# A change to a kernel

A Trainium2 kernel in raw Bass for eight cores. Each change is traced through the code before it is run; then its result is given, and at the end why.

## The inputs

The reference program's inputs, by name, type and shape, before any split over the cores:

~~~text
L0_attn_hidden_states: float32 [8, 512, 128]
L0_attn_Wq: float32 [128, 128]
L0_attn_Wk: float32 [128, 128]
L0_attn_Wv: float32 [128, 128]
L0_attn_Wb: float32 [128, 4]
L0_attn_conv_w_q: float32 [128, 4]
L0_attn_conv_w_k: float32 [128, 4]
L0_attn_conv_w_v: float32 [128, 4]
L0_attn_fir_short_w: float32 [4, 32, 5]
L0_attn_fir_long_w: float32 [4, 32, 64]
L0_attn_mlp_w1: float32 [144, 128]
L0_attn_mlp_b1: float32 [128]
L0_attn_mlp_w2: float32 [128, 4]
L0_attn_mlp_b2: float32 [4]
L0_attn_logit_temp: float32 [1]
L0_attn_conv_res_logit: float32 [4]
L0_attn_rms_w: float32 [32]
L0_attn_Wo: float32 [128, 128]
L0_ffn_W_r: float32 [128, 128]
L0_ffn_W_k: float32 [128, 128]
L0_ffn_W_v: float32 [128, 128]
L0_ffn_mu_r: float32 [128]
L0_ffn_mu_k: float32 [128]
L1_attn_in_proj_w: float32 [512, 128]
L1_attn_conv1d_w: float32 [256, 1, 4]
L1_attn_conv1d_bias: float32 [256]
L1_attn_x_proj_w: float32 [96, 256]
L1_attn_dt_proj_w: float32 [256, 64]
L1_attn_dt_proj_b: float32 [256]
L1_attn_A_log: float32 [256, 16]
L1_attn_D: float32 [256]
L1_attn_conv1db_w: float32 [256, 1, 4]
L1_attn_conv1db_bias: float32 [256]
L1_attn_x_projb_w: float32 [96, 256]
L1_attn_dt_projb_w: float32 [256, 64]
L1_attn_dt_projb_b: float32 [256]
L1_attn_A_b_log: float32 [256, 16]
L1_attn_D_b: float32 [256]
L1_attn_out_proj_w: float32 [128, 256]
L1_attn_fft_conv_w: float32 [512, 512, 5]
L1_attn_fft_conv_b: float32 [512]
L1_ffn_integration_weight: float32 [128]
L1_ffn_mu: float32 [128]
L1_ffn_router_w1: float32 [128, 32]
L1_ffn_router_b1: float32 [32]
L1_ffn_router_w2: float32 [32, 8]
L1_ffn_router_b2: float32 [8]
L1_ffn_halt_w1: float32 [128, 32]
L1_ffn_halt_b1: float32 [32]
L1_ffn_halt_w2: float32 [32, 1]
L1_ffn_halt_b2: float32 [1]
L1_ffn_expert_w1: float32 [8, 256, 64]
L1_ffn_expert_b1: float32 [8, 64]
L1_ffn_expert_w2: float32 [8, 64, 384]
L1_ffn_expert_b2: float32 [8, 384]
L1_ffn_shared_w1: float32 [256, 64]
L1_ffn_shared_b1: float32 [64]
L1_ffn_shared_w2: float32 [64, 384]
L1_ffn_shared_b2: float32 [384]
L1_ffn_shared_weight: float32 []
L1_ffn_refine_w1: float32 [128, 256]
L1_ffn_refine_b1: float32 [256]
L1_ffn_refine_w2: float32 [256, 128]
L1_ffn_refine_b2: float32 [128]
~~~

## The kernel

This version passes the check below. Parts that the changes do not touch are left out, as marked.

~~~python
import concourse.bass as bass
from concourse import mybir
from contextlib import ExitStack
import numpy as np
F32 = mybir.dt.float32
BF16 = mybir.dt.bfloat16
ALU = mybir.AluOpType
ACT = mybir.ActivationFunctionType
AXX = mybir.AxisListType.X
B, L, D = 8, 512, 128
H, DK, CH = 4, 32, 32
NCH = L // CH
# ... lines 13 to 27 left out
def shape_tables():
# ... lines 29 to 31 left out
    t = {"ident": np.eye(128), "ones_mean": np.full((128, 128), 1 / 128), "head_ones": blk, "head_mean": blk / 32,
# ... lines 33 to 117 left out
class Mem:
# ... lines 119 to 146 left out
        self.ps = [ctx.enter_context(nc.psum_tensor(f"ps{i}", [128, 512], F32)) for i in range(8)]
# ... lines 148 to 150 left out
    def T(self, name):
        a, n = TAT[name]
        return self.t[:, a:a + n]
    def s(self, i):
        return self.work[:, i, :]
# ... lines 156 to 158 left out
class Half:
    def __init__(self, m, h):
        self.m, self.h_no, self.L, self.NT = m, h, L // 2, NT // 2
        self.cols = slice(self.L * h, self.L * h + self.L)
        self.ones, self.small, self.sel, self.W, self.T = m.ones, m.small, m.sel, m.W, m.T
        self.xd, self.hd = m.xd[:, self.cols], m.hd[:, self.cols]
        self.ps = [m.ps[4 * h + i % 4][:, 0:self.L] for i in range(8)]
    def s(self, i):
        return self.m.work[:, i, self.cols]
SM = {"temp": 0, "res": 1, "pconst": 5, "sw": 21, "omsw": 22, "A": 23, "one_mu_r": 87, "one_mu_k": 88}
COMPUTE = ("tensor", "vector", "scalar", "gpsimd")
def emit(eng, parts):
    due = [(next(p, None), i, p) for i, p in enumerate(parts)]
    due = [x for x in due if x[0] is not None]
    while due:
        _, i, p = due.pop(due.index(min(due, key=lambda x: x[:2])))
# ... lines 175 to 177 left out
class Stream:
# ... lines 179 to 181 left out
    def program(self, engine, eng, sems, met):
        for i, (start, (_, progs)) in enumerate(self.stages):
# ... lines 184 to 191 left out
            elif i and engine in progs:
# ... lines 193 to 204 left out
def run_block(nc, *streams):
    streams = [x if isinstance(x, Stream) else Stream((0, x)) for x in streams]
    with ExitStack() as st:
        sems = [stage_sems(nc, st, x, STAGE_SEMS) for x in streams]
        mets = [st.enter_context(nc.semaphore(f"stage_met_{i}")) for i in range(len(streams))]
        with nc.Block() as block:
            for engine, open_ in (("sync", block.sync), ("tensor", block.tensor), ("vector", block.vector),
                                  ("scalar", block.scalar), ("gpsimd", block.gpsimd)):
                if any(engine in progs for x in streams for _, (_, progs) in x.stages):
                    open_(lambda eng, engine=engine: emit(eng, [x.program(engine, eng, sems[i], mets[i]) for i, x in enumerate(streams)]))
# ... lines 215 to 217 left out
def ln_tensor(nc, pe, S, m, x, scr, banks, loaded=0):
# ... lines 219 to 275 left out
def constants(nc, m):
    prep, sm = prep_of(m), m.small
    AT = 45
    def vector(v, S):
# ... lines 280 to 283 left out
        for i, (w, mu, one_mu) in enumerate(((prep[:, 384:512], "mur", "one_mu_r"), (prep[:, 512:640], "muk", "one_mu_k"))):
# ... lines 285 to 297 left out
        link(nc.vector.tensor_copy(sm[:, 5:21], m.T("floor")))
# ... lines 299 to 326 left out
    def tensor(pe, S):
# ... lines 328 to 337 left out
        for b in range(4):
            for r in range(4):
                last = nc.tensor.matmul(m.ps[7][32 * r:32 * r + 32, 256 + 16 * b:272 + 16 * b], m.T("ident")[:, 32 * b:32 * b + 32], rates[:, :, :, r], start=True, stop=True)
        last.then_inc(S["decay_rows"], 1)
    def gpsimd(g, S):
        yield 0
        g.wait_ge(m.loads["tables"], 16)
        nc.gpsimd.tensor_copy(m.eye[:, 0:128], m.T("ident"))
        nc.gpsimd.tensor_copy(m.eye[:, 128:160], m.T("ident_st")).then_inc(m.marks["identities"], 1)
        nc.gpsimd.tensor_copy(m.sel[:, 0:8, :].rearrange("p q (r c) -> p (q r) c", c=32), m.T("ident_st").unsqueeze(2).to_broadcast([128, 32, 32]))
        nc.gpsimd.tensor_copy(m.sel[:, 8:16, :].rearrange("p n (e c) -> p (n e) c", e=2), m.T("ident")[:, 0:16].unsqueeze(2).to_broadcast([128, 16, 64]))
# ... lines 349 to 408 left out
def stream_stat(nc, m, what, s, first=0, end=L, start=False, stop=False):
    bank, row, src = {"mean": (MEAN_PS, 0, streams_of(m)[s]), "sq": (SQ_PS, 32, m.s(STREAM_SQ[s])), "abs": (ABS_PS, 64, m.s(STREAM_ABS[s]))}[what]
    return nc.tensor.matmul(m.ps[bank][row:row + 16, first:end], m.T("stat_sel")[:, 16 * s:16 * s + 16], src[:, first:end], start=start, stop=stop)
# ... lines 412 to 415 left out
def l0_inputs(nc, m, d):
# ... lines 417 to 429 left out
    def tap_weights(g, S):
# ... lines 431 to 433 left out
        for q in range(4):
            nc.gpsimd.tensor_tensor(stacked_taps(m)[:, q, 0:FIR_GROUPS, :], m.T("ident_st").unsqueeze(1).to_broadcast([128, FIR_GROUPS, 32]),
                                    weights[:, q, :].unsqueeze(2).to_broadcast([128, FIR_GROUPS, 32]), ALU.mult).then_inc(m.marks["tap_weights"], 1)
    def tensor(pe, S):
# ... lines 438 to 440 left out
        for i, p in enumerate((2, 0, 1)):
# ... lines 442 to 448 left out
        for i, slot in enumerate((0, 1)):
            pe.wait_ge(S["squares"], i + 1)
            nc.tensor.matmul(m.ps[1 + i][:, :], m.T("head_ones"), m.s(slot), start=True, stop=True).then_inc(S["norms"], 1)
# ... lines 452 to 455 left out
    def scalar(a, S):
        yield 0
        yield from ln_scalar(nc, a, S, m, (0, 1, 2), (0, 1))
        for i, p in enumerate((2, 0, 1)):
# ... lines 460 to 470 left out
        for i, slot in enumerate((RQ, RK)):
            a.wait_ge(S["norms"], i + 1)
            nc.scalar.activation(m.s(slot), m.ps[1 + i][:, :], ACT.Ln, bias=m.small[:, 121:122]).then_inc(S["logs"], 1)
        for i, slot in enumerate((RQ, RK)):
# ... lines 475 to 525 left out
def l0_delta(nc, m):
# ... lines 527 to 534 left out
    FL_STATS_AT = (13, 14)
# ... lines 536 to 540 left out
    gmask = lambda name: m.T(name).unsqueeze(1).to_broadcast([128, GRP, 32])
# ... lines 542 to 547 left out
    low, high = m.T("row_low")[:, 0:1], m.T("row_high")[:, 0:1]
    eye, eye_st = m.eye[:, 0:128], m.eye[:, 128:160].unsqueeze(1).to_broadcast([128, GRP, 32])
    def tensor(pe, S):
# ... lines 551 to 645 left out
        for n in range(1, NCH):
# ... lines 647 to 662 left out
            if n in FL_STATS_AT:
                pe.wait_ge(S["abs_sq"], 6)
                part = FL_STATS_AT.index(n)
                for what in ("mean", "sq", "abs"):
                    stream_stat(nc, m, what, 1, 256 * part, 256 * part + 256)
        hidden(nc, m, 3)
    def vector(v, S):
# ... lines 670 to 680 left out
        for i, s in enumerate(LEVELS):
# ... lines 682 to 792 left out
    def gpsimd(g_, S):
# ... lines 794 to 799 left out
        nc.gpsimd.tensor_tensor(ch(m.s(ATT_ST)), ch(m.s(ATT_ST)), st_over_chunks(m.T("causal_st")), ALU.mult).then_inc(S["attn"], 1)
# ... lines 801 to 811 left out
def l0_gate(nc, m):
# ... lines 813 to 821 left out
    def tensor(pe, S):
# ... lines 823 to 844 left out
        for t in range(NT):
            last = nc.tensor.transpose(m.ps[PROB_PS][0:16, 128 * t:128 * t + 128], pr[:, 16 * t:16 * t + 16], m.T("ident"))
# ... lines 847 to 849 left out
        for k in range(4):
            nc.tensor.matmul(m.ps[PB[k]][:, :], m.T("prob_sel")[0:16, 128 * k:128 * k + 128], m.s(PRT)[0:16, :], start=True, stop=True).then_inc(S["prob_bc"], 1)
        yield 42
        pe.wait_ge(S["o_sq"], 1)
        nc.tensor.matmul(m.ps[NORM_PS][:, :], m.T("head_mean"), m.s(T1), start=True, stop=True).then_inc(S["o_ms"], 1)
# ... lines 855 to 964 left out
SKIP = 29
C_XT, C_XP, C_T = 18, 20, 23
C_ACC = 33
C_CREP, C_H, C_DBU, C_HC = 0, (80, 31, 4, 5), (22, 75, 6, 7), 23
# ... lines 969 to 986 left out
def conv_products(m, o, part):
    yq, col = channel_spectra(m), slice(128 * o, 128 * o + 128)
    near = lambda q, k: m.combos[:, q - 1, k, :] if q else yq[:, k, 2:2 + NC]
    return [(m.fw[:, (2, 1, 0, 3, 4)[q], k, col], near(q, k)) for k in range(4) for q in CONV_Q[part][k // 2]]
# ... lines 991 to 1001 left out
def l1_inputs(nc, m):
# ... lines 1003 to 1007 left out
    def near(r):
        y = yq[:, 2 * r:2 * r + 2, :]
        return [(m.combos[:, q, 2 * r:2 * r + 2, :], y[:, :, 2 + off:2 + off + NC], y[:, :, 2 - off:2 - off + NC], op)
                for q, (off, op) in enumerate([(o, op) for op in (ALU.add, ALU.subtract) for o in (1, 2)])]
# ... lines 1012 to 1053 left out
    def scalar(a, S):
# ... lines 1055 to 1096 left out
        for k in range(2):
            for e, out in enumerate((C_ACC + k, SKIP + k)):
                nc.scalar.activation(m.s(out), m.s(C_X1[2 * e + k]), ACT.Copy, scale=m.W("Dp")[:, 2 * e + k:2 * e + k + 1]).then_inc(S["skip"], 1)
    def vector(v, S):
# ... lines 1101 to 1107 left out
        for i, (e, k) in enumerate(i4):
# ... lines 1109 to 1160 left out
        link(nc.gpsimd.memset(yq[:, :, YW - 2:YW], 0.0))
        g.wait_ge(S["xd"], 1)
        for step in row_parts(nc, m, 0):
            link(step)
        for r in range(2):
            g.wait_ge(S["spectra"], 2 * r + 2)
            y = yq[:, 2 * r:2 * r + 2, :]
            mirror, ends = y[:, :, 2 + NF:6 + NF], y[:, :, 6:2:-1]
            link(nc.gpsimd.tensor_copy(mirror, ends) if r == 0 else nc.gpsimd.tensor_scalar(mirror, ends, -1.0, None, ALU.mult))
            for out, a, b, op in near(r):
                last = nc.gpsimd.tensor_tensor(out, a, b, op)
            last.then_inc(S[f"near{r}"], 1)
    return "proj", {"sync": sync, "tensor": tensor, "vector": vector, "scalar": scalar, "gpsimd": gpsimd}
class Named(dict):
    def __init__(self, base, of):
        self.base, self.of = base, of
    def __missing__(self, name):
        self[name] = self.base[f"{self.of}_{name}"]
        return self[name]
def l1_joined(nc, m):
    (_, first), (_, second) = l1_inputs(nc, m), l1_core(nc, m)
    def program(engine):
        def run(eng, S):
            yield from first[engine](eng, Named(S, "in"))
            for t in second[engine](eng, Named(S, "scan")):
                yield SCAN_AT + t
        return run
    return "projscan", {engine: program(engine) for engine in first}
def l1_core(nc, m):
    pc = m.work[:, C_PC, :].bitcast(BF16).rearrange("p (e n) -> p e n", e=2)
    u = m.work[:, C_U:C_U + 4, :]
    xc = lambda o: m.s(C_XC[o])
    sq = xc
    HALF = L // 2 + 1
    DA_PS, B_PS, C_PS, SUM_PS, OUT_PS, POWER_PS = (0, 1), (2, 3), 4, 5, 6, 7
    TILE_COUNT, GROUP = 64, 4
    GROUPS = TILE_COUNT // GROUP
    PHASES = [(k, e) for k in range(2) for e in range(2)]
    def tile_of(i):
        ph, ng, b = i // 16, i % 16 // 4, i % 4
        k, e = PHASES[ph]
        return k, e, ng, b
    rep_no = lambda i: 4 * (i // 16) + i % 4
    last_tile = lambda q: 16 * (q // 4) + 12 + q % 4
    pair_of = lambda i: REPS[rep_no(i) % len(REPS)]
    loaded = lambda i: (m.moved[f"in{rep_no(i) % len(REPS)}"], 64 * (rep_no(i) // len(REPS) + 1))
    hs = [m.s(i) for i in C_H]
    hc = lambda i: m.s(C_HC + i % 8)
    h_of, dbu_of = (lambda i: hs[i % len(hs)]), (lambda i: m.s(C_DBU[i % 4]))
    da_of = lambda i: m.ps[DA_PS[i % 2]]
    units = ([("conv", o, part) for o in range(4) for part in ("odd", "even")]
             + [("chan", t, 0) for t in range(NT)] + [("time", j, part) for j in range(4) for part in ("odd", "even")])
    CONV, CHAN, TIME = 0, 8, 12
    width = {"conv": NC, "chan": L, "time": HALF}
    bank = lambda i: m.ps[UNIT_PS[i % 2]]
    def products(i):
        kind, a, b = units[i]
        if kind == "conv":
            return conv_products(m, a, b)
        if kind == "chan":
            return [(xc(k)[:, 128 * a:128 * a + 128], m.inv[:, k, :]) for k in range(4)]
        c, r = a // 2, a % 2
        odd = b == "odd"
        col = 128 * c + 256 * (r != odd)
        return [(u[:, t, col:col + 128], m.dft[:, int(odd), t, 0:HALF]) for t in range(NT)]
    cut = lambda unit, size: [(unit, j, min(j + size, len(products(unit)))) for j in range(0, len(products(unit)), size)]
    order = [(unit, end, len(products(unit))) for unit, end in EARLY]
    order += [x for i in range(CONV + len(EARLY), CHAN) for x in cut(i, 5)]
    order += [(CHAN, 0, 2), (CHAN + 1, 0, 2), (CHAN, 2, 3), (CHAN + 1, 2, 3), (CHAN, 3, 4), (CHAN + 1, 3, 4)]
    order += [x for i in range(CHAN + 2, len(units)) for x in cut(i, 2)]
    closes = lambda x: x[2] == len(products(x[0]))
    cost = lambda x: (x[2] - x[1]) * width[units[x[0]][0]]
    SPECTRAL_END = 45
    HALF_SUM = TILE_COUNT // 2 + 6
    sm = m.small
    area = m.s(DWORK + 33)[:, 256:400]
    stat = lambda what, k: area[:, 8 * what + k:8 * what + k + 1]
    c_copied = lambda i: i % GROUP == 2 and i // GROUP + 1 < GROUPS
    def operands(unit, first, end):
        kind = units[unit][0]
        free = [("leave", unit - 2)] if first == 0 and unit >= 2 else []
        return free + {"conv": [], "chan": [("xc", end - 1)], "time": [("leave", CHAN + end - 1)]}[kind]
    ROW_PARTS_AT = (0, 1, 2, 3, 4, 5)
    LAGS = {"join": 2, "xc": 2, "rates": 2, "leave": 0, "unit": 0, "stats": 1}
    def plan():
        p2 = range(4)
        late = lambda kind, p: {"conv": CONV, "time": TIME}[kind] + 2 * p + 1
        scalar = [[("leave", u_) for u_ in range(len(units))], [(w, p) for p in p2 for w in ("tanh", "gate")], [("square", p) for p in p2],
                  [(w, k) for k in range(2) for w in ("log", "mag")], [("rstd", k) for k in range(2)], [("branch", k) for k in range(2)]]
        pool = [[("join", p) for p in range(8)], [("xc", p) for p in p2], [("rates", k) for k in range(2)]]
        vector, tensor = [[("stats", k) for k in range(2)]], [[("power", k) for k in range(2)], [("project", k) for k in range(2)]]
        after = {("leave", u_): [("unit", u_)] for u_ in range(len(units))}
        for p in p2:
            after[("join", p)], after[("join", 4 + p)] = [("leave", late("conv", p))], [("leave", late("time", p))]
            after[("tanh", p)], after[("gate", p)], after[("xc", p)] = [("join", p)], [("tanh", p)], [("gate", p)]
            after[("square", p)] = [("join", 4 + p)]
            if p >= 2:
                after[("leave", CONV + 2 * p)] += [("xc", p - 2)]
                after[("leave", TIME + 2 * p)] += [("join", 4 + p - 2)]
        for k in range(2):
            after[("power", k)] = [("square", 2 * k + 1), ("leave", len(units) - 1)] + [("log", 0)] * k
            for a, b in (("log", "power"), ("mag", "log"), ("stats", "mag"), ("rstd", "stats"), ("rates", "rstd"), ("branch", "rates"), ("project", "branch")):
                after[(a, k)] = [(b, k)]
        after[("project", 0)] += [("leave", len(units) - 1)]
        takes = {"leave": 0.4, "square": 0.62, "tanh": 0.64, "gate": 0.64, "log": 0.64, "mag": 0.64, "rstd": 0.4, "branch": 0.64,
                 "join": 1.6, "xc": 1.25, "power": 0.0, "rates": 0.5, "stats": 0.0, "project": 0.0}
        ended, todo, spent, total, slack = {}, list(order), 0, sum(map(cost, order)), 0.0
        at = {engine: [] for engine in ("pieces", "scalar", "pool", "vector", "tensor")}
        for i in range(TILE_COUNT):
            ready = lambda what: all(ended.get(x, i) + LAGS.get(x[0], 0) < i for x in what)
            pieces = []
            while todo and spent + cost(todo[0]) / 2 <= total * min(1, (i + 1) / SPECTRAL_END) and ready(operands(*todo[0])):
                x = todo.pop(0)
                pieces.append(x)
                spent += cost(x)
                if closes(x):
                    ended[("unit", x[0])] = i
            at["pieces"].append(pieces)
            slack = min(slack + 0.45, 0.9)
            for engine, queues, room in (("scalar", scalar, 1.0 - 0.6 * c_copied(i)), ("pool", pool, 0.01 if slack > -1.0 else 0.0), ("vector", vector, 1.0), ("tensor", tensor, 1.0)):
                now = []
                for queue in queues:
                    while queue and ready(after[queue[0]]):
                        need = takes[queue[0][0]] + 0.22 * (queue[0][0] == "leave" and units[queue[0][1]][0] == "chan")
                        if need > room and engine != "pool" or room <= 0:
                            break
                        room -= need
                        if engine == "pool":
                            slack -= need
                        now.append(queue.pop(0))
                        ended[now[-1]] = i
                at[engine].append(now)
        assert not todo and not any(scalar + pool + vector + tensor), (todo, scalar, pool, vector, tensor)
        return at
    at = plan()
    def sync(sp, S):
        yield 0
        for q in range(4, 4 * len(PHASES)):
            if q == 4:
                for i in range(1, 4):
                    sp.wait_ge(m.moved[f"out{i}"], 16)
                for j in range(4):
                    sp.wait_ge(m.moved[f"in{j}"], 64)
            if q >= len(REPS):
                sp.wait_ge(S["dbu"], last_tile(q - len(REPS)) + 1)
                sp.wait_ge(S["da"], last_tile(q - len(REPS)) + 1)
            load_rows(sp, m, q)
    def tensor(pe, S):
        yield 0
        def b_rows(g):
            _, e, ng, _ = tile_of(GROUP * g)
            if e:
                pe.wait_ge(S["row_parts"], 1)
            if g >= 2:
                pe.wait_ge(S["dbu"], GROUP * (g - 1))
            nc.tensor.matmul(m.ps[B_PS[g % 2]][:, :], m.sel[0:96, ng, :], pc[0:96, e, :], start=True, stop=True).then_inc(S["b_rows"], 1)
        def c_rows(g):
            _, e, ng, _ = tile_of(GROUP * g)
            if g:
# ... lines 1320 to 1329 stand in the diff
            pe.wait_ge(S["unit_out"], len(units))
            pe.wait_ge(S["squares"], 2 * k + 2)
            if k:
                pe.wait_ge(S["mag_log"], 1)
# ... lines 1334 to 1339 stand in the diff
            for i in range(GROUP * g, GROUP * g + GROUP):
                if i < TILE_COUNT - 1:
                    pe.wait_ge(S["hc"], i + 1)
                else:
# ... lines 1344 to 1350 stand in the diff
        pe.wait_ge(made["delta"], 3)
        c_rows(0)
        pe.wait_ge(made["near0"], 1)
        pe.wait_ge(made["spectra"], 4)
        for unit, end in EARLY:
            ps = conv_products(m, 0, ("odd", "even")[unit])
            for j in range(end):
                nc.tensor.matmul(m.ps[UNIT_PS[unit]][:, 0:NC], ps[j][0], ps[j][1], start=(j == 0), stop=False)
        pe.wait_ge(made["delta"], 4)
        for i in range(TILE_COUNT):
            g = i // GROUP
            if i % GROUP == 0 and g + 1 < GROUPS:
                b_rows(g + 1)
                c_rows(g + 1)
            for unit, first, end in at["pieces"][i]:
                kind = units[unit][0]
                if (unit, first) == (EARLY[1][0], EARLY[1][1]) or (unit, first) == (EARLY[0][0], EARLY[0][1]):
                    pe.wait_ge(made["near1"], 1)
                if first == 0 and unit >= 2:
                    pe.wait_ge(S["unit_out"], unit - 1)
                if kind == "chan":
                    pe.wait_ge(S["xc"], end)
                if kind == "time":
                    pe.wait_ge(S["unit_out"], CHAN + end)
                ps = products(unit)
                for j in range(first, end):
                    last = nc.tensor.matmul(bank(unit)[:, 0:width[kind]], ps[j][0], ps[j][1], start=(j == 0), stop=(j == len(ps) - 1))
                if end == len(ps):
                    last.then_inc(S["unit"], 1)
            for what, k in at["tensor"][i]:
                if what == "power":
                    power(k)
                    continue
                if k == 0:
                    pe.wait_ge(S["unit_out"], len(units))
                pe.wait_ge(S["branch"], k + 1)
                project(k, sq(2 * k), first=(k == 0))
                if k:
                    pe.wait_ge(S["y"], 1)
                    project(0, m.s(C_ACC))
            if i % GROUP == 2 and g:
                add(g - 1)
        add(GROUPS - 1)
        pe.wait_ge(S["y"], 2)
        project(1, m.s(C_ACC + 1), last=True).then_inc(S["proj"], 1)
    def scalar(a, S):
        yield 0
        def c_copy(g):
            a.wait_ge(S["c_rows"], g + 1)
            if g >= 2:
                a.wait_ge(S["hc"], GROUP * (g - 1))
            nc.scalar.activation(m.s(C_CREP + g % 2), m.ps[C_PS][:, :], ACT.Copy).then_inc(S["c_sb"], 1)
        def leave(i):
            kind, p, b = units[i]
            w = width[kind]
            a.wait_ge(S["unit"], i + 1)
            bias = {}
            if kind == "chan":
                out = u[:, p, :]
            elif b == "odd":
                out = m.s(C_TH[p % 2])[:, 0:w]
                if kind == "conv" and p >= 2:
                    a.wait_ge(S["xc"], p - 1)
                if kind == "time":
                    a.wait_ge(S["xc"], 4)
                    if p >= 2:
                        a.wait_ge(S["combined"], 4 + p - 1)
            else:
                out = xc(p)[:, 0:w]
                if kind == "conv":
                    bias = {"bias": m.W("fftb")[:, p:p + 1]}
            nc.scalar.activation(out, bank(i)[:, 0:w], ACT.Identity if bias else ACT.Copy, **bias).then_inc(S["unit_out"], 1)
        def tanh(p):
            a.wait_ge(S["combined"], p + 1)
            nc.scalar.activation(m.s(C_TH[p % 2]), xc(p), ACT.Tanh, scale=0.5).then_inc(S["tanh"], 1)
        def gate(p):
            a.wait_ge(S["tanh"], p + 1)
            nc.scalar.activation(m.s(C_TH[p % 2]), m.s(C_TH[p % 2]), ACT.Identity, bias=sm[:, 108:109], scale=0.5).then_inc(S["gated"], 1)
        def square(p):
            a.wait_ge(S["combined"], 4 + p + 1)
# ... lines 1431 to 1444 left out
        def branch(k):
            a.wait_ge(S["rates"], k + 1)
            nc.scalar.activation(sq(2 * k), sq(2 * k), ACT.Identity, bias=stat(6, k), scale=stat(4, k)).then_inc(S["branch"], 1)
        do = {"leave": leave, "tanh": tanh, "gate": gate, "square": square, "log": log, "mag": mag, "rstd": rstd, "branch": branch}
        for i in range(TILE_COUNT):
            k, e, ng, b = tile_of(i)
            if i >= 2:
                a.wait_ge(S["h"], i - 1)
            if ng == 0:
                a.wait_ge(*loaded(i))
            c = 16 * b + 4 * (2 * e + k) + ng
            nc.scalar.activation(da_of(i)[:, :], m.s(pair_of(i)[0]), ACT.Exp, scale=m.a_rep[:, c:c + 1]).then_inc(S["da"], 1)
            if i == 0:
                c_copy(0)
            if c_copied(i):
                c_copy(i // GROUP + 1)
            for what, which in at["scalar"][i]:
                do[what](which)
    def vector(v, S):
        yield 0
        link = linker(v, S["chain"])
        def dbu(i):
            _, _, ng, _ = tile_of(i)
            v.wait_ge(S["b_rows"], i // GROUP + 1)
            if ng == 0:
                v.wait_ge(*loaded(i))
            if i >= len(C_DBU):
                v.wait_ge(S["h"], i - len(C_DBU) + 1)
            nc.vector.tensor_tensor(dbu_of(i), m.s(pair_of(i)[1]), m.ps[B_PS[i // GROUP % 2]][:, :], ALU.mult).then_inc(S["dbu"], 1)
        made = Named(S.base, "in")
        dbu(0)
        for i in range(TILE_COUNT):
            if i == 1:
                v.wait_ge(made["pool_chain"], 8)
                v.wait_ge(made["skip"], 4)
            if i + 1 < TILE_COUNT:
                dbu(i + 1)
            _, e, _, _ = tile_of(i)
            v.wait_ge(S["dbu"], i + 1)
            v.wait_ge(S["da"], i + 1)
            if i >= len(hs):
                v.wait_ge(S["hc"], i - len(hs) + 1)
            s = slice(None) if e == 0 else slice(None, None, -1)
            nc.vector.tensor_tensor_scan(h_of(i)[:, s], da_of(i)[:, s], dbu_of(i)[:, s], 0.0, ALU.mult, ALU.add).then_inc(S["h"], 1)
            if i == HALF_SUM:
                v.wait_ge(S["summed"], TILE_COUNT // 2)
                nc.vector.tensor_tensor(m.s(C_ACC), m.s(C_ZS), m.ps[SUM_PS][:, :], ALU.mult).then_inc(S["y"], 1)
            for _, k in at["vector"][i]:
                v.wait_ge(S["mag"], k + 1)
                nc.vector.bn_stats(area[:, 64 + 8 * k:70 + 8 * k], sq(2 * k)).then_inc(S["bn"], 1)
                v.wait_ge(S["bn"], k + 1)
                nc.vector.bn_aggr(area[:, k:k + 9:8], area[:, 64 + 8 * k:70 + 8 * k]).then_inc(S["stats"], 1)
        last = TILE_COUNT - 1
        v.wait_ge(S["h"], last + 1)
        v.wait_ge(S["c_sb"], GROUPS)
        v.wait_ge(S["summed"], last - 7)
        nc.vector.tensor_tensor(hc(last), h_of(last), m.s(C_CREP + (GROUPS - 1) % 2), ALU.mult).then_inc(S["hc_last"], 1)
        v.wait_ge(S["summed"], TILE_COUNT)
        nc.vector.tensor_tensor(m.s(C_ACC + 1), m.s(C_ZS + 1), m.ps[SUM_PS][:, :], ALU.mult).then_inc(S["y"], 1)
        v.wait_ge(S["proj"], 1)
        nc.vector.tensor_tensor(m.xd[:, :], m.x[:, :], m.ps[OUT_PS][:, :], ALU.add)
    def gpsimd(g, S):
        yield 0
        link = linker(g, S["pool_chain"])
        def combine(j):
            unit = (CONV, TIME)[j // 4] + 2 * (j % 4) + 1
            kind, p, _ = units[unit]
            odd, out = m.s(C_TH[p % 2]), xc(p)
            plus, minus = (ALU.add, ALU.subtract) if kind == "conv" or p % 2 else (ALU.subtract, ALU.add)
            low = 3 if kind == "conv" else 1
            g.wait_ge(S["unit_out"], unit + 1)
            if kind == "conv":
                link(nc.gpsimd.tensor_tensor(out[:, L - 2:L], out[:, NC - 2:NC], odd[:, NC - 2:NC], plus))
            link(nc.gpsimd.tensor_tensor(out[:, HALF:L + 1 - low], out[:, HALF - 2:low - 1:-1], odd[:, HALF - 2:low - 1:-1], minus))
            nc.gpsimd.tensor_tensor(out[:, 0:HALF], out[:, 0:HALF], odd[:, 0:HALF], plus).then_inc(S["combined"], 1)
        def finish(p):
            g.wait_ge(S["gated"], p + 1)
            nc.gpsimd.tensor_tensor(xc(p), xc(p), m.s(C_TH[p % 2]), ALU.mult).then_inc(S["xc"], 1)
        def rates(k):
            g.wait_ge(S["rstd"], k + 1)
# ... lines 1525 to 1533 stand in the diff
            if i < TILE_COUNT - 1:
                g.wait_ge(S["h"], i + 1)
# ... lines 1536 to 1541 stand in the diff
                if i < ROW_PARTS_AT[-1]:
                    link(next(parts))
                else:
                    next(parts).then_inc(S["row_parts"], 1)
                    g.wait_ge(S["row_parts"], 1)
            for what, which in at["pool"][i]:
                do[what](which)
    return "scan", {"sync": sync, "tensor": tensor, "vector": vector, "scalar": scalar, "gpsimd": gpsimd}
MASK, RF, HID, HM = DWORK, DWORK + 6, DWORK + 7, DWORK + 12
WGT = DWORK + 4
INT, VEL, HALT = DWORK + 16, DWORK + 17, DWORK + 18
SG, SA, SPT, XM, ACCV, TA = DWORK + 19, DWORK + 22, DWORK + 25, DWORK + 28, DWORK + 29, DWORK + 30
TOK, ONE_HOT = 71, 72
TILES = 4
D_LN = (XM, ACCV, TA)
MASK_BANKS = (4, 5, 6)
def mask(m, i):
    return m.work[:, MASK + i // 2, :].bitcast(BF16)[:, 512 * (i % 2):512 * (i % 2) + 512]
def l1_route(nc, m, halves):
    MEAN_B, VAR_B, M1_B, E1_B, LOGIT_B, HALT_B, ROUTE_B = (5, 0), (6, 1), (7, 2), (3, 4, 0, 1), 6, 3, 7
    tok = m.s(TOK)
    lg, mx, m2, eq = tok[:, 0:32], tok[:, 32:36], tok[:, 36:40], tok[:, 40:72]
    picked, apart, wt = tok[:, 72:76], tok[:, 76:80], tok[:, 80:88].rearrange("p (r t) -> p r t", r=2)
    hot = m.s(ONE_HOT).bitcast(BF16)[:, 0:256].rearrange("p (t k) -> p t k", k=64)
    second = hot.rearrange("p t (g k) -> p t g k", g=2)[:, :, :, 8:16]
    twice = lambda ap: ap.unsqueeze(2).to_broadcast([128, NT, 2, 8])
    rb = m.s(ONE_HOT).bitcast(BF16)[:, 512:1024]
    e8 = lambda ap: ap.rearrange("p (t k) -> p t k", k=8)
    b8 = lambda ap: ap.unsqueeze(2).to_broadcast([128, NT, 8])
    dec = m.T("dec").unsqueeze(1).to_broadcast([128, NT, 8])
    eye = m.eye[:, 0:128]
    mask_bank = lambda i: m.ps[MASK_BANKS[i % len(MASK_BANKS)]]
    marks = m.marks
    def tensor(pe, S):
        yield 0
        for h, v in enumerate(halves):
            nc.tensor.matmul(m.ps[MEAN_B[h]][:, v.cols], m.ones, v.xd, start=True, stop=True).then_inc(S["ln_mean"], 1)
        for h, v in enumerate(halves):
            pe.wait_ge(S["ln_squared"], h + 1)
            nc.tensor.matmul(m.ps[VAR_B[h]][:, v.cols], m.ones, v.s(D_LN[1]), start=True, stop=True).then_inc(S["ln_var"], 1)
        for h, v in enumerate(halves):
            pe.wait_ge(S["h_ready"], h + 1)
            nc.tensor.matmul(m.ps[M1_B[h]][:, v.cols], m.W("m1")[:, 0:128], v.hd, start=True, stop=True).then_inc(S["hid"], 1)
        def expert_hidden(i):
            nc.tensor.matmul(m.ps[E1_B[i]][:, :], m.W("e1")[:, 128 * i:128 * i + 128], m.hd, start=True, stop=True).then_inc(S["hid"], 1)
        expert_hidden(0)
        for h in range(2):
            pe.wait_ge(marks["hidden"], h + 1)
            for t in (2 * h, 2 * h + 1):
                last = nc.tensor.matmul(m.ps[LOGIT_B][:, 8 * t:8 * t + 8], m.s(HID)[:, 128 * t:128 * t + 128], m.W("rw2"), start=True, stop=True)
        last.then_inc(S["logits"], 1)
        for i in range(1, 4):
            expert_hidden(i)
        yield 12
        pe.wait_ge(S["one_hot"], 1)
        pe.wait_ge(marks["hidden"], 6)
        def masks(i):
            if i >= len(MASK_BANKS):
                pe.wait_ge(marks["masks"], i - len(MASK_BANKS) + 1)
            nc.tensor.matmul(mask_bank(i)[:, :], m.sel[0:32, 8 + i, :], rb[0:32, :], start=True, stop=True).then_inc(S["mask"], 1)
        for t in range(NT):
            last = nc.tensor.matmul(m.ps[ROUTE_B][0:64, 128 * t:128 * t + 128], hot[:, t, :], eye, start=True, stop=True)
        last.then_inc(S["routes"], 1)
        def spread_weights(h):
            for r in range(2):
                for t in range(2):
                    c = 256 * r + 128 * t
                    last = nc.tensor.matmul(m.ps[ROUTE_B][:, c:c + 128], wt[:, r, 2 * h + t:2 * h + t + 1].to_broadcast([128, 128]), m.T("ident"), start=True, stop=True)
            last.then_inc(S["w_bc"], 1)
        pe.wait_ge(S["routes_low"], 1)
        for i in range(3):
            masks(i)
        nc.tensor.matmul(m.ps[HALT_B][:, :], m.W("hw2"), m.s(HID), start=True, stop=True).then_inc(S["halt_lin"], 1)
        for i in (3, 4):
            masks(i)
        pe.wait_ge(S["weights"], 1)
        pe.wait_ge(marks["routes"], 1)
        spread_weights(0)
        for i in (5, 6, 7):
            masks(i)
        yield W_AT
        pe.wait_ge(marks["weights"], 1)
        spread_weights(1)
    def scalar(a, S):
        yield 0
        nc.scalar.preload_act_table_set(LN_EXP)
        for h, v in enumerate(halves):
            a.wait_ge(S["ln_centred"], h + 1)
            nc.scalar.activation(v.s(D_LN[1]), v.s(D_LN[0]), ACT.Square).then_inc(S["ln_squared"], 1)
        for h, v in enumerate(halves):
# ... lines 1632 to 1636 left out
        for h, v in enumerate(halves):
# ... lines 1638 to 1652 left out
    def vector(v_, S):
# ... lines 1654 to 1657 left out
        for h, v in enumerate(halves):
            v_.wait_ge(S["ln_mean"], h + 1)
            nc.vector.tensor_tensor(v.s(D_LN[0]), v.xd, m.ps[MEAN_B[h]][:, v.cols], ALU.subtract).then_inc(S["ln_centred"], 1)
        for h, v in enumerate(halves):
# ... lines 1662 to 1666 left out
        for r, top in enumerate((mx, m2)):
# ... lines 1668 to 1685 left out
        for h, v in enumerate(halves):
# ... lines 1687 to 1695 left out
def expert_times():
    part = lambda h, it, kinds: [(h, it, w, s) for w in kinds for s in range(3)]
    order = part(0, 0, "bg") + part(1, 0, "b") + [(0, 1, "hid", 0)] + part(1, 0, "g")
    order += part(0, 1, "b") + [(0, 1, "a", 0), (1, 1, "hid", 0)] + part(0, 1, "ag")[1:]
    order += part(1, 1, "b") + [(0, 2, "hid", 0)] + part(1, 1, "a") + [(0, 2, "out", 0)] + part(1, 1, "g")
# ... lines 1701 to 1707 left out
def l1_steps(nc, m, out_dram):
# ... lines 1709 to 1714 left out
    before = (0, len(OUTS[0]))
# ... lines 1716 to 1721 left out
    def tensor(pe, S):
        for it in range(2):
# ... lines 1724 to 1735 left out
            for i, (what, s) in enumerate(OUTS[it]):
# ... lines 1737 to 1739 left out
                if it == 0 and i < TILES:
                    if h_no:
                        pe.wait_ge(*((marks["masks"], 7), (marks["masks"], 8), (marks["masks"], 6), (marks["weights"], 2))[i])
                    elif i == 3:
# ... lines 1744 to 1781 left out
    def scalar(a, S):
        for it in range(2):
# ... lines 1784 to 1798 left out
            for i, (what, s) in enumerate(OUTS[it]):
# ... lines 1800 to 1889 left out
def fold_weights(nc, m, d):
# ... lines 1891 to 1897 left out
    def row_piece(v, S, j):
        t, i, part = j // 4, j % 4 // 2, j % 2
        low, high, first, second, fold = ((RE_LOW, RE_HIGH, RE_LOW, RE_HIGH, ALU.subtract), (IM_LOW, IM_HIGH, IM_HIGH, IM_LOW, ALU.add))[i]
        row = lambda r: m.fw[:, t, r, :]
        if part == 0:
# ... lines 1903 to 1906 left out
    def tap_piece(v, S, j):
        i, k, part = j // 8, j % 8 // 2, j % 2
        lo, hi = [m.fw[:, t, k, :] for t in TAP_PAIRS[i]]
        if part == 0:
# ... lines 1911 to 1936 left out
    def sync(sp, S):
        yield AT + 9
        sp.wait_ge(S["sums"], 10)
        for i, r in enumerate((RE_HIGH, IM_HIGH)):
# ... lines 1941 to 1954 left out
def lay_out(inputs, np):
# ... lines 1956 to 1962 left out
    cols = lambda a: np.reshape(a, (-1, 128)).T
# ... lines 1964 to 1977 left out
    w["Wvf"], w["mur"], w["muk"] = F("W_v").T, F("mu_r"), F("mu_k")
    w["inp"] = C("in_proj_w").T
# ... lines 1980 to 1984 left out
    for e in range(2):
        for k in range(2):
            t[:, e, k, 0:32] = xp[e, 64:96, 128 * k:128 * k + 128].T
            t[:, e, k, 64:128] = xp[e, 0:64, 128 * k:128 * k + 128].T
            u[64:128, e, k] = dp[e, 128 * k:128 * k + 128].T
# ... lines 1990 to 1993 left out
    w["outp"] = C("out_proj_w").T.reshape(2, 128, 128).transpose(1, 0, 2)
# ... lines 1995 to 2008 left out
    w["e1b"] = E("expert_b1").reshape(4, 128).T
# ... lines 2010 to 2021 left out
    arrays["prep"] = np.concatenate([A("Wq"), A("Wk"), A("Wv"), F("W_r").T, F("W_k").T], 1)
    arrays["taps"] = np.concatenate([rows(A("conv_w_" + n).T) for n in "qkv"], 1)
    fw = C("fft_conv_w").transpose(2, 1, 0)
    re, im = fw[:, :256], fw[:, 256:]
    high = lambda part: np.concatenate([z(TAPS, 1, 512), part[:, :128:-1]], 1)
# ... lines 2027 to 2048 left out
~~~

## The check

Each version is built for the chip and then run in the instruction-level simulator with its race detector on. The run must end, and the outputs must be finite and agree with the reference within bounds. A version can fail by a data race, a semaphore race, a deadlock, NaN or inf, wrong values, a read of memory that it has not written, or a refusal by the build. The simulator fills memory that was never written with NaN and refuses most reads of bytes that still belong to an earlier tile. The race detector takes semaphore waits and drains, with what follows from them, as order. Queue order serves between TensorE's matmuls and transposes, except in the row-tile case below; on another engine it does not order a compute instruction's write after an earlier compute instruction's read, whatever the distance. It also counts as data races, when nothing orders them, two engines on one PSUM bank and 32-partition quadrant, reads included; two matmuls from different row tiles of one tiling mode into one bank and quadrant; and two Pool instructions in which different Q7 cores both read or both write the same 16 partitions, the cores being counted from each operand's start partition. A wait on an engine's compute instruction covers its earlier compute instructions. Most reads of SBUF or PSUM bytes last written under another tensor's name are refused, padding included.

## Change 1, to the kernel above

~~~diff
--- before.py
+++ after.py
@@ -1320,10 +1320,12 @@
                 pe.wait_ge(S["c_sb"], g)
             nc.tensor.matmul(m.ps[C_PS][:, :], m.sel[0:96, 4 + ng, :], pc[0:96, e, :], start=True, stop=True).then_inc(S["c_rows"], 1)
         def skip(k):
-            pe.wait_ge(S["skip"], k + 1)
+            pe.wait_ge(made["skip"], 4)
             if k:
                 pe.wait_ge(S["y"], 1)
-            nc.tensor.matmul(m.ps[SUM_PS][:, :], m.T("ident"), m.s(C_ACC + k), start=True, stop=False)
+            for j, part in enumerate((C_ACC + k, SKIP + k)):
+                last = nc.tensor.matmul(m.ps[SUM_PS][:, :], m.T("ident"), m.s(part), start=(j == 0), stop=False)
+            last.then_inc(S["skip"], 1)
         def project(k, what, first=False, last=False):
             return nc.tensor.matmul(m.ps[OUT_PS][:, :], m.W("outp")[:, 128 * k:128 * k + 128], what, start=first, stop=last)
         def power(k):
@@ -1334,6 +1336,7 @@
             for j in range(2):
                 last = nc.tensor.matmul(m.ps[POWER_PS][:, :], m.T("ident"), sq(2 * k + j), start=(j == 0), stop=(j == 1))
             last.then_inc(S["power"], 1)
+        made = Named(S.base, "in")
         def add(g):
             if g in (0, GROUPS // 2):
                 skip(int(g > 0))
@@ -1344,7 +1347,6 @@
                     pe.wait_ge(S["hc_last"], 1)
                 q = slice(32 * (i % 4), 32 * (i % 4) + 32)
                 nc.tensor.matmul(m.ps[SUM_PS][q, :], m.T("ident_st"), hc(i), start=False, stop=(i % 32 >= 28)).then_inc(S["summed"], 1)
-        made = Named(S.base, "in")
         pe.wait_ge(made["pool_chain"], 8)
         pe.wait_ge(made["delta"], 1)
         b_rows(0)
@@ -1525,9 +1527,6 @@
             nc.gpsimd.tensor_tensor(stat(4, k), stat(3, k), sm[:, 114 + k:115 + k], ALU.mult)
             link(nc.gpsimd.tensor_tensor(stat(5, k), stat(3, k), sm[:, 118 + k:119 + k], ALU.mult))
             nc.gpsimd.tensor_tensor(stat(6, k), stat(5, k), stat(0, k), ALU.mult).then_inc(S["rates"], 1)
-        for k in range(2):
-            g.wait_ge(Named(S.base, "in")["skip"], 2 * k + 2)
-            nc.gpsimd.tensor_tensor(m.s(C_ACC + k), m.s(C_ACC + k), m.s(SKIP + k), ALU.add).then_inc(S["skip"], 1)
         parts = row_parts(nc, m, 1)
         do = {"join": combine, "xc": finish, "rates": rates}
         for i in range(TILE_COUNT):
@@ -1536,6 +1535,8 @@
                 g.wait_ge(S["c_sb"], i // GROUP + 1)
                 if i >= 8:
                     g.wait_ge(S["summed"], i - 7)
+                elif C_HC + i in (SKIP, SKIP + 1):
+                    g.wait_ge(S["skip"], 2)
                 nc.gpsimd.tensor_tensor(hc(i), h_of(i), m.s(C_CREP + i // GROUP % 2), ALU.mult).then_inc(S["hc"], 1)
             if i in ROW_PARTS_AT:
                 g.wait_ge(S["hc"], i + 1)
~~~

### Trace

1. The diff, hunk by hunk.
 - Tensor `skip(k)`: the wait becomes `made["skip"]` >= 4. Two identity matmuls into `m.ps[SUM_PS]` (bank 5) read slots `C_ACC + k` and `SKIP + k`, and the last one increments `S["skip"]`.
 - `made = Named(S.base, "in")` moves above `add`; its old line goes.
 - Pool: the loop of two adds `C_ACC + k += SKIP + k` goes, with its waits on in_skip >= 2 and 4 and its two increments of scan skip.
 - Pool main loop: a new `elif C_HC + i in (SKIP, SKIP + 1)` waits for `S["skip"]` >= 2 before the write of `hc(i)`.

2. Names and operands. `made` is bound before `add(0)` is first called, so the closure resolves. `made["skip"]` is in_skip, incremented by ScalarE once per `(k, e)`, so 4 in all, and `S["skip"]` is scan_skip, a different semaphore. Slots 33/34 and 29/30 are written by those four activations. The matmuls read SBUF and write 512 fp32 columns, one bank. j=0 has `start=True` and j=1 has `start=False`, so the sum C_ACC + SKIP forms in bank 5. The operands are legal.

3. Does the sum in PSUM replace the old add? Slot 33+k is now read unsummed, and slot 29+k is added by the second matmul. Then `hc` products accumulate with `start=False`. The arithmetic is equivalent as long as slots 29 and 30 still hold the skip data.

4. What did the removed Pool waits cover? Pool waited for in_skip 4 before it wrote hc(0) in slot 23. Now hc(0) waits for `S["h"]` >= 1 and `S["c_sb"]` >= 1. `c_copy(0)` runs on ScalarE after the whole `first[engine]` program, skip activations included, and a wait on an engine's compute instruction covers its earlier compute instructions. That order survives.

5. Who overwrites slots 29 and 30? `hc(i)` is slot 23 + i%8: hc(0)=23, hc(5)=28, hc(6)=29=SKIP, hc(7)=30=SKIP+1. So the new wait fires at i=6 and i=7. For i=8 the branch is `S["summed"]` >= 1. At i=6 Pool needs scan_skip >= 2.

6. When does scan_skip reach 2? Its printed increments are now only `last.then_inc(S["skip"], 1)`, once per call of `skip`. `add(g)` calls it for g in (0, 8). `add(g - 1)` runs where i % 4 == 2: `add(0)` at i=6, `add(1)` at i=10, `add(8)` at i=38. So value 1 comes at tensor i=6, and value 2 only within `add(8)`.

7. Can TensorE reach `add(8)` while Pool stands at i=6? `add(0)` waits for hc >= 1..4, which Pool has delivered (hc(0)..hc(5), value 6). `add(1)` handles i=4..7: hc >= 5 and 6 pass, then i=6 asks `pe.wait_ge(S["hc"], i + 1)`, that is 7. Increment 7 is the multiply that Pool holds behind scan_skip >= 2. TensorE stands in `add(1)`, which precedes `add(8)` on its queue. The cycle is closed: Pool needs `skip(1)`, and `skip(1)` lies behind hc(6).

8. Is there a second route? `skip(1)` also waits for `S["y"]` >= 1, issued by VectorE at i = HALF_SUM = 38 after summed >= 32. VectorE has four `h` slots, so h(10) waits for hc >= 10 - 4 + 1 = 7 and stands too. ScalarE then waits for `S["h"]` >= 11 at i=12. No engine supplies the missing increment. Left-out lines 1431 to 1444 sit in ScalarE's square/log/mag code and show nothing; the previous design had exactly two increments of scan_skip, both on Pool, and both are deleted.

9. Could a fault surface earlier? Up to the stall, `skip(0)` only reads 33 and 29 after in_skip 4, and hc(0)..hc(5) write 23..28, disjoint from them. Bank 5 is written by TensorE alone before the first y. The row parts at i=0..5 each follow their own `hc` wait as before. Nothing new races before the stall.

10. Weighing: the wait does guard a genuine overlap, since slot 30 is read only at g=8 while hc(7) writes it long before. The threshold 2 is unreachable in that order on every schedule. The forecast is a hang, with Pool at i=6, TensorE in `add(1)` and VectorE at h(10).

Verdict before the run: it deadlocks (chance of passing: 2 in 100).

### Result

The version deadlocked.

~~~text
DeadlockException: Deadlock detected!
simulate(): machine quiescent with 40 timeline(s) still parked — deadlock:
  core 0 I-1209: parked on SemWait { wait: SyncWait { sync_type: semaphore, id: 171, ant_name: Some("pool0_27"), wait_mode: sem_ge_imm, wait_value: Some(7), wait_reg: None }, receive_overhead_ns: 29 }
  core 0 I-141: parked on SemWait { wait: SyncWait { sync_type: semaphore, id: 144, ant_name: Some("pool0_0"), wait_mode: sem_ge_imm, wait_value: Some(13), wait_reg: None }, receive_overhead_ns: 0 }
  core 0 I-2017: parked on SemWait { wait: SyncWait { sync_type: semaphore, id: 171, ant_name: Some("pool0_27"), wait_mode: sem_ge_imm, wait_value: Some(7), wait_reg: None }, receive_overhead_ns: 7 }
[cut]
~~~

## Trying a fix

Steps 7 and 8 found it: I-1209 and I-2017 want `pool0_27` >= 7, fitting `hc` in `add(1)` and h(10); I-141's 13 is likely SyncE's `dbu`; the rest is cut. Slot 29 needs `skip(0)` first; slot 30 must be consumed before hc(7), while bank 5 is occupied.

~~~diff
--- before.py
+++ after.py
@@ -1324,5 +1324,5 @@
             if k:
                 pe.wait_ge(S["y"], 1)
-            for j, part in enumerate((C_ACC + k, SKIP + k)):
+            for j, part in enumerate((C_ACC + k, SKIP)[:2 - k]):
                 last = nc.tensor.matmul(m.ps[SUM_PS][:, :], m.T("ident"), m.s(part), start=(j == 0), stop=False)
             last.then_inc(S["skip"], 1)
@@ -1528,4 +1528,6 @@
             link(nc.gpsimd.tensor_tensor(stat(5, k), stat(3, k), sm[:, 118 + k:119 + k], ALU.mult))
             nc.gpsimd.tensor_tensor(stat(6, k), stat(5, k), stat(0, k), ALU.mult).then_inc(S["rates"], 1)
+        g.wait_ge(Named(S.base, "in")["skip"], 4)
+        nc.gpsimd.tensor_tensor(m.s(C_ACC + 1), m.s(C_ACC + 1), m.s(SKIP + 1), ALU.add)
         parts = row_parts(nc, m, 1)
         do = {"join": combine, "xc": finish, "rates": rates}
@@ -1536,6 +1538,6 @@
                 if i >= 8:
                     g.wait_ge(S["summed"], i - 7)
-                elif C_HC + i in (SKIP, SKIP + 1):
-                    g.wait_ge(S["skip"], 2)
+                elif C_HC + i == SKIP:
+                    g.wait_ge(S["skip"], 1)
                 nc.gpsimd.tensor_tensor(hc(i), h_of(i), m.s(C_CREP + i // GROUP % 2), ALU.mult).then_inc(S["hc"], 1)
             if i in ROW_PARTS_AT:
~~~

`skip(0)` needs only `hc` counts up to 4 afterwards, so its increment releases hc(6). The k=0 sum stays in PSUM; Pool sums only k=1. Its read of slot 30 is covered by the `hc` >= 1 wait at i=0, before hc(7), and `add(7)` orders its result before `skip(1)`. The second `skip` increment follows Pool's wait through hc(6). The remaining risk is a left-out dependency at tensor i=6, or a build refusal; both look small. Chance of passing: 90 in 100.

The patched version passed the check.

The run confirms that the deadlock is gone and that nothing it hid shows; it does not test each hunk alone, and the patched version was not run on a chip. The patch cures the fault but gives up the k=1 half: Pool adds again. The `hc` counts up to 4 are waited for in `add(0)`, behind the increment, so they do not hold it; `skip(0)` itself waits only for in_skip >= 4. Naming `dbu` rested on left-out `REPS`.

## Why change 1 failed

The deciding rule comes from the code: a wait needs an increment that does not lie behind it. Before the change both adds stood ahead of Pool's main loop, so they depended on no `hc`. Pool's wait for its own hc(0) then put their reads of slots 29 and 30 before hc(6) and hc(7). A chip would hang too, since the Trainium skill's hang-debugging page lists unsatisfiable semaphore waits as a cause.

The trace in hindsight. The trace's forecast was right, and by the true cause. Steps 5 to 7 decided it.

Step 8 is false in "ScalarE then waits for `S["h"]` >= 11 at i=12". At i=10 `c_copied` holds, and `c_copy(3)` asks for hc >= 4 * (3 - 1) = 8 after da(10) is issued. ScalarE therefore stops at i=10 at the latest, with hc at 6; the cycle is unchanged.

The first run shows no fault ahead of the stall, which was the question of step 9. Its claim that TensorE alone writes bank 5 rested partly on unprinted lines, such as ScalarE's 1431 to 1444. The trace named no second fault, and the patched version showed none.

To carry over. When a wait is added or a semaphore's increments move from one engine to another, find the point at which the producer reaches each awaited count, and check that no wait before that point needs, directly or through another engine, the instruction held by the wait or one queued behind it.
